# A change to a kernel

A Trainium2 kernel in raw Bass. Each change is traced through the code before it is run; then its result is given, and at the end why.

## The inputs

From the reference program:

~~~python
kernel_name = 'mk_early_fusion_embed_d1_tok_img256_r4_a2ace6'
~~~

The reference program's inputs, by name, type and shape:

~~~text
x: float32 [8, 64, 64, 64]
x_txt: int32 [8, 128]
L0_tok_Wq: float32 [64, 64]
L0_tok_bq: float32 [64]
L0_tok_Wk: float32 [64, 64]
L0_tok_bk: float32 [64]
L0_tok_Wv: float32 [64, 64]
L0_tok_bv: float32 [64]
L0_tok_Wo: float32 [64, 64]
L0_tok_bo: float32 [64]
L0_txt_shared_embedding: float32 [12504, 64]
L0_txt_hash_weights_table: float32 [25000, 2]
L0_attn_Wf: float32 [64, 512]
L0_attn_Uf: float32 [128, 512]
L0_attn_bf: float32 [512]
L0_attn_Wb: float32 [64, 512]
L0_attn_Ub: float32 [128, 512]
L0_attn_bb: float32 [512]
L0_attn_Wd: float32 [256, 512]
L0_attn_Ud: float32 [128, 512]
L0_attn_bd: float32 [512]
L0_attn_Wo: float32 [128, 64]
L0_attn_bo: float32 [64]
L0_ffn_attention_mask: float32 [8, 1, 1, 1024]
L0_ffn_wr: float32 [64, 1]
L0_ffn_br: float32 [1]
L0_ffn_w1: float32 [64, 256]
L0_ffn_b1: float32 [256]
L0_ffn_w2: float32 [256, 64]
L0_ffn_b2: float32 [64]
~~~

## The kernel

This version passes the check below. Parts that the changes do not touch are left out, as marked.

~~~python
from contextlib import ExitStack
import concourse.bass as bass
from concourse import mybir
F32 = mybir.dt.float32
F16 = mybir.dt.float16
BF16 = mybir.dt.bfloat16
I32 = mybir.dt.int32
ALU = mybir.AluOpType
ACT = mybir.ActivationFunctionType
AX = mybir.AxisListType
B, D, W = 8, 64, 64
GS, NH = 8, 8
T_IMG, T_TXT = (W // GS) ** 2, 128
T = T_IMG + T_TXT
HID = 128
PAIRS = B // 2
STRIPS = W // GS
SC = GS * B
TOK = T * B
CH_T = 16
CC = CH_T * B
CHUNKS = T // CH_T
TXT_CHUNKS = T_TXT // CH_T
IMG_CHUNKS = T_IMG // CH_T
HALF = T // 2
KEEP = max(1, int(0.5 * T)) - 1
EPS = 1e-5
HASH_P, HASH_M, HASH_IC = 100003, 12500, 4
HASH_A = (12345, 20011)
HASH_B = (6789, 54321)
VOCAB = 25000
DIGIT = 128
H_SCALE = 2.0 ** 15
U_SCALE = 2.0 ** 4
X_SCALE = 2.0 ** 12
W_SCALE = H_SCALE * U_SCALE / X_SCALE
SEED_SCALE = 2.0 ** 5
SEED_IDENT = H_SCALE * U_SCALE / SEED_SCALE
Z_ACT = 0.5 / (H_SCALE * U_SCALE)
NEG = -30000.0
ROOT_MAGIC = float(0x5f3759df)
GELU_C, GELU_S = 0.044715, 0.7978845608028654
PA = {}
# ... lines 44 to 51 left out
PA_N = _at
PA_FIRST = PA["Uf"][0]
PB = {}
# ... lines 55 to 59 left out
PB_N = _at
def build(nc, x, ids, table, hashw, packa, packb, out):
    with ExitStack() as ctx:
        def sb(name, shape, dt=F32):
            return ctx.enter_context(nc.sbuf_tensor(name, shape, dt))
        def psum(name):
            return ctx.enter_context(nc.psum_tensor(name, [128, 512], F32))
        def sem(name):
            return ctx.enter_context(nc.semaphore(name))
        ca = sb("ca", [128, PA_N])
        cb = sb("cb", [65, PB_N])
        def A(name, rows=128):
            return ca[0:rows, PA[name][0]:PA[name][1]]
        def Bc(name, rows=D):
            return cb[0:rows, PB[name][0]:PB[name][1]]
        X = sb("X", [128, 2, PAIRS * GS * W])
# ... lines 76 to 115 left out
        XK = sb("XK", [128, TOK], F16)
        XC = sb("XC", [128, TOK], F16)
        WK = sb("WK", [128, 2 * 512], F16)
        WC = sb("WC", [128, 2 * 512], F16)
        ident16 = sb("ident16", [128, 128], F16)
        Ua = sb("Ua", [128, 3 * 512], F16)
        Ul = sb("Ul", [128, 3 * 512], F16)
        Wda = sb("Wda", [128, 2 * 512], F16)
        Wdl = sb("Wdl", [128, 2 * 512], F16)
        G = [sb(f"G{d}", [128, 2, 5, B]) for d in range(2)]
        prod = [sb(f"prod{d}", [128, 2, B]) for d in range(2)]
        osc = [sb(f"osc{d}", [128, B]) for d in range(2)]
        H = [sb(f"H{d}", [128, B]) for d in range(2)]
        ha = [sb(f"ha{d}", [128, B], F16) for d in range(2)]
        hb = [sb(f"hb{d}", [128, B], F16) for d in range(2)]
        zc = sb("zc", [128, 32])
        zcs = [sb(f"zcs{p}", [128, 32], F16) for p in range(2)]
        hist = sb("hist", [128, CC])
        sq = sb("sq", [D, CC])
        cen = sb("cen", [D, CC])
        var, var_nh, rstd, rt, ru, three_half = [sb(n, [128, 1]) for n in ("var", "var_nh", "rstd", "rt", "ru", "three_half")]
        xn = sb("xn", [65, CC])
        h2 = sb("h2", [D, CC])
        wrow = sb("wrow", [128, TOK])
        usq = sb("usq", [128, 256])
# ... lines 141 to 151 left out
        keep = sb("keep", [128, CHUNKS])
        fin = sb("fin", [128, CHUNKS, D])
        zA, zB, p_small, p_a, p_b, p_x0, p_x1, p_t = [psum(n) for n in (
            "zA", "zB", "p_small", "p_a", "p_b", "p_x0", "p_x1", "p_t")]
        p_x = [p_x0, p_x1]
        s_ca, s_cl, s_cb, s_ids = sem("s_ca"), sem("s_cl"), sem("s_cb"), sem("s_ids")
        s_x = [sem("s_x0"), sem("s_x1")]
        xt_copied = [sem("xt_copied0"), sem("xt_copied1")]
        L = {n: [sem(f"s_{n}{d}") for d in range(2)] for n in (
            "zgfi zo gates ogate prod cell osc tanhc ha hfull hb".split())}
        S = {n: sem("s_" + n) for n in (
            "xr qsum qp_mm qp qm qk_mm qk score_mm score negmax exp rsum xt_mm pt_mm pt y_mm yrow yt_mm y c_mm cmask ctxv ctxb "
            "o_mm h1 wq cen sq var root bc_mm xs xk_img x_img xk_txt xc_txt x_txt hash hidx gath txt tt_mm tt_copy weights memset "
            "tsum tmean tcen tsq tvar tseed tnewton txtn tn_mm spread first_h wd lat zc zcs "
            "f_mm h2 fcen fsq cenc fvar varp vseed newton fbc xn "
            "r_mm wrow u_mm usq uin uin2 uth ug y2_mm bt at ab_mm ab wc_mm wcol equal beats pool_beats rank keep fin out"
        ).split()}
        block = ctx.enter_context(nc.Block())
        x_dram = x.rearrange("(p two) c (g w) h -> g (two c) p (w h)", two=2, w=GS)
        WEIGHTS = 23
        ROOTS = 13
        EARLY = IMG_CHUNKS - 1
        xt_bank, XT_ORDER = (p_x0, p_x1, p_a, zA), (2, 0, 1, 3)
        def xcols(tile, rows, j):
            return tile[rows, T_IMG * B:TOK].rearrange("d (t b) -> d b t", b=B)[:, 4 * j:4 * j + 4, :]
        def tn_bank(rows, j):
            return p_x[j][rows, :].rearrange("d (b t) -> d b t", b=4)
        UP, DOWN = slice(0, D), slice(D, 128)
        tcols = h1T[:, T_IMG * B:TOK].rearrange("d (t b) -> d b t", b=B)
        tc = [p_x[d][:, B:2 * B] for d in range(2)]
        z_bank = (zA, p_a)
        o_bank = (zB, p_small)
        def own(i):
            return wrow[0:HALF, i * HALF * B:(i + 1) * HALF * B].rearrange("p (t b) -> p t b", b=B)
        def rival(j, n):
            return wcol[:, 8 * j:8 * j + 8].rearrange("p (o b) -> p o b", o=1).broadcast_to([HALF, n, B])
        def tb(ap):
            return ap[:, :].rearrange("p (t b) -> p t b", b=B)
        def earlier(lo, hi):
            return A("before", HALF)[:, lo:hi].rearrange("p (t o) -> p t o", o=1).broadcast_to([HALF, hi - lo, B])
        STORE_CHUNKS = 3
        BEATS = 7
        def store(queue, c):
            k0, k1 = STORE_CHUNKS * c, STORE_CHUNKS * (c + 1)
            queue.wait_ge(S["fin"], k1)
            queue.dma_start(out[k0 * CC:k1 * CC, :].rearrange("(k p) d -> p k d", p=128),
                            fin[:, k0:k1, :]).then_inc(S["out"], 16)
        @block.sync
        def _(sp):
            def load_strip(n, s):
                sp.dma_start(X[:, s, :].rearrange("q (p n) -> q p n", p=PAIRS),
                             x_dram[bass.ds(n, 1)].rearrange("g q p n -> (g q) p n")).then_inc(s_x[s], 16)
# ... lines 204 to 218 left out
        def _(pool):
            for d in range(2):
                pool.memset(G[d][:, :, 0:4, :], 0.0).then_inc(L["gates"][d], 1)
                pool.memset(G[d][:, :, 4, :], 0.0).then_inc(L["ogate"][d], 1)
                pool.memset(ha[d][:, :], 0.0).then_inc(L["ha"][d], 1)
                pool.memset(hb[d][:, :], 0.0).then_inc(L["hb"][d], 1)
            pool.memset(three_half[:, :], 1.5).then_inc(S["memset"], 1)
            pool.memset(t_three[:, :], 1.5).then_inc(S["memset"], 1)
# ... lines 227 to 232 left out
            def h_(ins):
                done[0] += 1
                ins.then_inc(S["hash"], 1)
                pool.wait_ge(S["hash"], done[0])
            def mod(val, m):
                h_(pool.tensor_scalar(hq[:, :], val, 1.0 / m, None, ALU.mult))
                h_(pool.tensor_scalar(hm[:, :], hq[:, :], -float(m), None, ALU.mult))
                h_(pool.tensor_tensor(val, val, hm[:, :], ALU.add))
                h_(pool.tensor_scalar(hm[:, :], val, 0.0, float(m), ALU.is_lt, ALU.mult))
                h_(pool.tensor_tensor(val, val, hm[:, :], ALU.add))
                h_(pool.tensor_scalar(hm[:, :], val, float(m), -float(m), ALU.is_ge, ALU.mult))
                h_(pool.tensor_tensor(val, val, hm[:, :], ALU.add))
# ... lines 245 to 277 left out
            def w_(ins):
                wd[0] += 1
                ins.then_inc(S["weights"], 1)
            def settle():
                pool.wait_ge(S["weights"], wd[0])
            def g_block(ap, n):
                return ap.rearrange("p (n c) -> p n c", n=n)[:, :, 0:128]
            pool.wait_ge(s_cl, 16)
# ... lines 286 to 325 left out
            pool.tensor_tensor(txt[:, :, :], emb[:, 0, :, :], emb[:, 1, :, :], ALU.add).then_inc(S["txt"], 1)
            def each(ap):
                return ap[:, :].rearrange("p (b o) -> p b o", o=1).broadcast_to([128, B, D])
            pool.wait_ge(S["tsum"], 1)
            pool.tensor_scalar(tmean[:, :], tmean[:, :], 1.0 / D, None, ALU.mult).then_inc(S["tmean"], 1)
            pool.wait_ge(S["tmean"], 1)
            pool.tensor_tensor(txtn[:, :, :], txt[:, :, :], each(tmean), ALU.subtract).then_inc(S["tcen"], 1)
            pool.wait_ge(S["tcen"], 1)
            pool.tensor_tensor(txt_sq[:, :, :], txtn[:, :, :], txtn[:, :, :], ALU.mult).then_inc(S["tsq"], 1)
# ... lines 335 to 343 left out
            pool.wait_ge(S["wd"], 1)
            pool.tensor_tensor(Wdl[:, :], Wdall, Wda[:, :], ALU.subtract).then_inc(S["wd"], 1)
            def newton(k):
                pool.wait_ge(S["vseed"], k + 1)
                for r in range(3):
                    for m, (o, a, b, op) in enumerate(((rt, rstd, rstd, ALU.mult), (ru, rt, var_nh, ALU.mult),
                                                       (rt, ru, three_half, ALU.add), (rstd, rt, rstd, ALU.mult))):
                        if 4 * r + m > 0:
                            pool.wait_ge(S["newton"], k * 12 + (4 * r + m))
                        pool.tensor_tensor(o[:, :], a[:, :], b[:, :], op).then_inc(S["newton"], 1)
# ... lines 354 to 358 left out
        def _(pe):
            def mm(o, l, r, start=True, stop=True):
                return pe.matmul(o, l, r, start=start, stop=stop, skip_group_check=True)
            def pixels_out(m, s, e, first=False):
                if e == 0:
                    pe.wait_ge(S["xr"], m + 1)
                if not first:
                    pe.wait_ge(xt_copied[e], (3 - 2 * e) * m)
                for r in XT_ORDER[3 * e:3 + e]:
                    for j in range(4):
                        last = pe.transpose(xt_bank[r][:, j * 128:j * 128 + 128], Xr[:, s, r, j, :], A("ident"))
                    last.then_inc(S["xt_mm"], 1)
            def query(m):
                pe.wait_ge(S["qsum"], m + 1)
                mm(p_small[:, 0:32], A("wq"), qsum[:, bass.ds(m * 32, 32)]).then_inc(S["qp_mm"], 1)
            def query_key(m):
                pe.wait_ge(S["qm"], m + 1)
                pe.wait_ge(xt_copied[0], 3 * m + 1)
                mm(p_a[:, :], A("wk"), qm[:, :]).then_inc(S["qk_mm"], 1)
            def scores(m, s):
                pe.wait_ge(S["qk"], m + 1)
                for p in range(PAIRS):
                    for j in range(4):
                        c = (p * GS + 2 * j) * 16
                        last = mm(p_b[32 * p:32 * p + 32, j * 128:j * 128 + 128], qk[:, c:c + 32], Xr[:, s, p, j, :])
                last.then_inc(S["score_mm"], 1)
            def probs_out(n):
                pe.wait_ge(S["exp"], n + 1)
                for j in range(4):
                    last = pe.transpose(p_t[:, j * 128:j * 128 + 128], prob[:, j * 128:j * 128 + 128], A("ident"))
                last.then_inc(S["pt_mm"], 1)
            def pixel_sums(n, s, next_copied):
                pe.wait_ge(S["pt"], n + 1)
                if next_copied is not None:
                    pe.wait_ge(xt_copied[1], next_copied)
                for p in range(PAIRS):
                    for j in range(4):
                        c = (p * 4 + j) * 128
                        last = mm(zA[32 * p:32 * p + 32, j * 128:j * 128 + 128],
                                  probT[:, j * 128 + 32 * p:j * 128 + 32 * p + 32], xT[:, s, c:c + 128])
                last.then_inc(S["y_mm"], 1)
            def sums_out(n):
                pe.wait_ge(S["yrow"], n + 1)
                for j in range(4):
                    last = pe.transpose(p_t[:, j * 128:j * 128 + 128], yrow[:, j * 128:j * 128 + 128], A("ident"))
                last.then_inc(S["yt_mm"], 1)
            def context(n):
                pe.wait_ge(S["y"], n + 1)
                mm(zB[:, :], A("wv"), ysb[:, :]).then_inc(S["c_mm"], 1)
            def attn_out(n, o=zB):
                pe.wait_ge(S["ctxb"], n + 1)
                if o is p_t:
                    pe.wait_ge(S["spread"], 1)
                for e in range(2):
                    mm(o[0:D, 32 * e:32 * e + 32], A(f"wo{e}"), ctxb[:, :], start=(e == 0), stop=False)
                    last = mm(o[0:D, 32 * e:32 * e + 32], A(f"res{e}"), qsum[:, bass.ds(n * 32, 32)], start=False)
                last.then_inc(S["o_mm"], 1)
# ... lines 416 to 449 left out
            def centre(c0, c1):
                mm(p_b[:, c0 * CC:c1 * CC], Bc("center"), h1T[:, c0 * CC:c1 * CC]).then_inc(S["cen"], 1)
            def variances(c0, c1, o=p_small):
                for k in range(c0, c1):
                    last = mm(o[:, k:k + 1], sqT[:, k * CC:k * CC + CC], Bc("mean")[:, 0:1])
                last.then_inc(S["var"], 1)
            def spread_roots(c0, c1):
                for k in range(c0, c1):
                    last = mm(p_t[:, k * CC:k * CC + CC], rcol[:, k:k + 1].broadcast_to([128, 128]), A("ident"))
                last.then_inc(S["bc_mm"], 1)
            probs_out(STRIPS - 1)
# ... lines 461 to 472 left out
            for b in range(B):
                last = pe.transpose(p_x[b // 4][:, (b % 4) * 128:(b % 4) * 128 + 128],
                                    txt2[:, b, :, :].rearrange("p i d -> p (i d)"), A("ident"))
            last.then_inc(S["tn_mm"], 1)
            pe.wait_ge(S["root"], ROOTS)
            spread_roots(0, EARLY)
            def last_chunk(u):
                if u == 1:
                    attn_out(STRIPS - 1, p_t)
                elif u == 3:
                    pe.wait_ge(S["h1"], STRIPS)
                    centre(EARLY, IMG_CHUNKS)
                elif u == 5:
                    pe.wait_ge(S["sq"], 2)
                    variances(EARLY, IMG_CHUNKS, p_t)
                elif u == 13:
                    pe.wait_ge(S["root"], 2 * ROOTS)
                    spread_roots(EARLY, IMG_CHUNKS)
            def U(part, net, g):
                return part[:, net * 512 + g * 128:net * 512 + g * 128 + 128]
            def z(g, d):
                return o_bank[d][:, 0:B] if g == 3 else z_bank[d][:, g * B:g * B + B]
            def seed(rows, t):
                pe.wait_ge(L["gates"][0], t + 1)
                for part in range(2):
                    mm(zA[:, 0:24], ident16[:, :], rows(part)[:, 0:24], start=(part == 0))
                pe.wait_ge(L["ogate"][0], t + 1)
                for part in range(2):
                    mm(zB[:, 0:B], ident16[:, :], rows(part)[:, 24:32], start=(part == 0))
            def inputs(d, t):
                token = t if d == 0 else -t + (T - 1)
                cols = bass.ds(token * B, B)
                pe.wait_ge(L["gates"][d], t + 1)
                for g in range(4):
                    if g == 3:
                        pe.wait_ge(L["ogate"][d], t + 1)
                    w = slice(d * 512 + g * 128, d * 512 + g * 128 + 128)
                    mm(z(g, d), WK[:, w], XK[:, cols], start=(g in (0, 3)))
                    mm(z(g, d), WC[:, w], XC[:, cols], start=False)
            def recur(d, net, t):
                def high(g):
                    for part in (Ua, Ul):
                        mm(z(g, d), U(part, net, g), ha[d][:, :], start=False)
                def low(g):
                    return mm(z(g, d), U(Ua, net, g), hb[d][:, :], start=False)
                pe.wait_ge(L["ha"][d], t + 1)
                for g in range(4):
                    high(g)
                pe.wait_ge(L["hb"][d], t + 1)
                for g in range(3):
                    last = low(g)
                last.then_inc(L["zgfi"][d], 1)
                low(3).then_inc(L["zo"][d], 1)
            def enc_body(c, ahead, extra=None):
                for u in range(CH_T):
                    t = c * CH_T + u
                    recur(0, 0, t)
                    inputs(1, t)
                    if extra is not None:
                        extra(u)
                    recur(1, 1, t)
                    if ahead or u < CH_T - 1:
                        inputs(0, c * CH_T + (u + 1))
            pe.wait_ge(S["weights"], WEIGHTS)
            pe.wait_ge(S["memset"], 5)
# ... lines 538 to 542 left out
            with pe.Fori(1, CHUNKS - 1) as c:
                enc_body(c, True)
            enc_body(CHUNKS - 1, False)
            for d in range(2):
                pe.wait_ge(L["ha"][d], T + 1)
                pe.wait_ge(L["hb"][d], T + 1)
            pe.wait_ge(S["wd"], 2)
            for g in range(4):
                for d in range(2):
                    c = slice(d * 512 + g * 128, d * 512 + g * 128 + 128)
                    for part, state in ((Wda, ha), (Wdl, ha), (Wda, hb)):
                        last = mm(p_t[:, 8 * g:8 * g + 8], part[:, c], state[d][:, :],
                                  start=(g == 0 and d == 0 and part is Wda and state is ha))
            last.then_inc(S["lat"], 1)
            pe.wait_ge(S["zcs"], 2)
            def mlp(u, k):
                if u == 1:
                    mm(p_t[0:D, 0:CC], A("Wo"), hist[:, :]).then_inc(S["f_mm"], 1)
                elif u == 2:
                    pe.wait_ge(S["h2"], k + 1)
                    mm(p_small[:, 0:CC], Bc("center"), h2[:, :]).then_inc(S["fcen"], 1)
                elif u == 3:
                    pe.wait_ge(S["fsq"], k + 1)
                    mm(p_a[:, 0:1], sq[:, :], Bc("mean")[:, 0:1]).then_inc(S["fvar"], 1)
                elif u == 6:
                    pe.wait_ge(S["newton"], 12 * k + 12)
                    mm(p_a[:, CC:2 * CC], rstd[:, :].broadcast_to([128, 128]), A("ident")).then_inc(S["fbc"], 1)
                elif u in (7, 8):
                    h = u - 7
                    pe.wait_ge(S["xn"], k + 1)
                    mm(p_b[:, h * 128:h * 128 + 128], Bc("w1", 65)[:, h * 128:h * 128 + 128], xn[:, :]).then_inc(S["u_mm"], 1)
                elif u == 9:
                    mm(p_a[:, 256:256 + CC], Bc("wr", 65), xn[:, :]).then_inc(S["r_mm"], 1)
                elif u == 11:
                    pe.wait_ge(S["ug"], k + 1)
                    mm(p_x1[:, 0:CC], A("w2a"), ug[:, 0:128], stop=False)
                elif u == 12:
                    mm(p_x1[:, 0:CC], A("w2b"), ug[:, 128:256], start=False).then_inc(S["y2_mm"], 1)
                elif u == 13:
                    pe.wait_ge(S["bt"], k + 1)
                    pe.wait_ge(S["at"], k + 1)
                    pe.transpose(p_x1[:, CC:2 * CC], parts[:, :], A("ident")).then_inc(S["ab_mm"], 1)
            def dec_body(k, behind, extra={}):
                for u in range(CH_T):
                    seed(lambda part: zcs[part][:, :], k * CH_T + (T + u))
                    if behind:
                        mlp(u, k - 1)
                    if u in extra:
                        extra[u]()
                    recur(0, 2, k * CH_T + (T + u))
            rivals = wrow[0:1, :].rearrange("p (h t b) -> p h t b", h=2, b=B)
            def rival_weights(hf):
                pe.wait_ge(S["wrow"], CHUNKS // 2 * (hf + 1))
                for b in range(B):
                    last = pe.transpose(p_t[0:HALF, 256 + 8 * hf + b:256 + 8 * hf + b + 1], rivals[:, hf, :, b],
                                        A("ident", 1)[:, 0:1])
                last.then_inc(S["wc_mm"], 1)
            dec_body(0, False)
            with pe.Fori(1, CHUNKS - 1) as k:
                dec_body(k, True)
            dec_body(CHUNKS - 1, True, {4: lambda: rival_weights(0)})
            pe.wait_ge(L["hb"][0], 2 * T + 1)
            for u in range(CH_T):
                mlp(u, CHUNKS - 1)
                if u == 10:
# ... lines 608 to 611 left out
            for k in range(CHUNKS):
                ih, c = k // (CHUNKS // 2), (k % (CHUNKS // 2)) * CC
                for m, part in enumerate((beats[0][ih], beats[1][ih], tie[ih])):
                    last = mm(p_small[:, k:k + 1], part[:, c:c + CC], ones16[:, 0:1], start=(k == 0 and m == 0))
            last.then_inc(S["rank"], 1)
        @block.scalar
        def _(act):
            def regroup(m, s, loads):
                act.wait_ge(s_x[s], 16 * loads)
                for p in range(PAIRS):
                    last = act.copy(Xr[:, s, p, :, :].rearrange("q j (w c) -> q j w c", c=16),
                                    Xv[s][:, p, :, :].rearrange("q w (j c) -> q j w c", c=16))
                last.then_inc(S["xr"], 1)
            def pixels(m, s, r):
                act.wait_ge(S["xt_mm"], 4 * m + (XT_ORDER.index(r) + 1))
                act.copy(xT[:, s, r * 512:r * 512 + 512], xt_bank[r][:, :]).then_inc(xt_copied[0], 1)
            def query_key(m):
                act.wait_ge(S["qk_mm"], m + 1)
                act.copy(qk[:, :], p_a[:, :]).then_inc(S["qk"], 1)
            def exps(m):
                act.wait_ge(S["negmax"], m + 1)
                for j in range(4):
                    c = j * 128
                    last = act.activation(prob[:, c:c + 128], score[:, c:c + 128], ACT.Exp, bias=negmax[:, j:j + 1],
                                          accum_out=esum[:, j:j + 1])
                last.then_inc(S["exp"], 1)
            def probs(n):
                act.wait_ge(S["pt_mm"], n + 1)
                act.copy(probT[:, :], p_t[:, :]).then_inc(S["pt"], 1)
            def sums(n):
                act.wait_ge(S["y_mm"], n + 1)
                act.wait_ge(S["rsum"], n + 1)
                for j in range(4):
                    last = act.activation(yrow[:, j * 128:j * 128 + 128], zA[:, j * 128:j * 128 + 128], ACT.Copy,
                                          scale=rsum[:, j:j + 1])
                last.then_inc(S["yrow"], 1)
            def sums_by_token(n):
                act.wait_ge(S["yt_mm"], n + 1)
                act.copy(ysb[:, :].rearrange("q (p j c) -> q j p c", p=PAIRS, j=4),
                         p_t[:, :].rearrange("q (j p c) -> q j p c", p=PAIRS, j=4)).then_inc(S["y"], 1)
            def strips(n, u, loads, last):
                pixels(n + 1, 1 - u, 0)
                pixels(n + 1, 1 - u, 1)
                probs(n)
                query_key(n + 1)
                if not last:
                    regroup(n + 2, u, loads)
                sums(n)
                sums_by_token(n)
                if not last:
                    pixels(n + 2, u, 2)
                exps(n + 1)
# ... lines 664 to 671 left out
            with act.Fori(0, STRIPS // 2 - 1) as i:
                for u in range(2):
                    strips(2 * i + u, u, i + 2, False)
            strips(STRIPS - 2, 0, 0, True)
            def squares(q, c0, c1):
                act.wait_ge(S["cen"], q)
                act.activation(sqT[:, c0 * CC:c1 * CC], p_b[0:D, c0 * CC:c1 * CC], ACT.Square).then_inc(S["sq"], 1)
            def roots(q, c0, c1):
                act.wait_ge(S["bc_mm"], q)
                act.copy(spread[:, c0 * CC:c1 * CC], p_t[:, c0 * CC:c1 * CC]).then_inc(S["spread"], 1)
            def image_high(q, c0, c1):
                act.wait_ge(S["xs"], q)
                act.copy(XK[:, c0 * CC:c1 * CC], xs[:, c0 * CC:c1 * CC]).then_inc(S["xk_img"], 1)
# ... lines 685 to 690 left out
            act.wait_ge(S["tn_mm"], 1)
            act.activation(xcols(XK, slice(0, 128), 1), tn_bank(slice(0, 128), 1), ACT.Copy, scale=X_SCALE).then_inc(S["xk_txt"], 1)
            roots(1, 0, EARLY)
            act.wait_ge(S["xc_txt"], 1)
            act.activation(xcols(XK, slice(0, 128), 0), tn_bank(slice(0, 128), 0), ACT.Copy, scale=X_SCALE).then_inc(S["xk_txt"], 1)
            image_high(1, 0, EARLY)
            def last_chunk(u):
                if u == 3:
                    squares(2, EARLY, IMG_CHUNKS)
                elif u == 13:
                    roots(2, EARLY, IMG_CHUNKS)
                elif u == 14:
                    image_high(2, EARLY, IMG_CHUNKS)
            def step(d, t, par):
                act.wait_ge(L["zgfi"][d], t + 1)
                act.activation(G[d][:, par, 1:4, :], z_bank[d][:, 0:3 * B].rearrange("p (g b) -> p g b", g=3), ACT.Tanh,
                               scale=Z_ACT).then_inc(L["gates"][d], 1)
                act.wait_ge(L["zo"][d], t + 1)
                act.activation(G[d][:, par, 4, :], o_bank[d][:, 0:B], ACT.Tanh, scale=Z_ACT).then_inc(L["ogate"][d], 1)
                act.wait_ge(L["cell"][d], t + 1)
                act.activation(tc[d], G[d][:, 1 - par, 0, :], ACT.Tanh, scale=0.5).then_inc(L["tanhc"][d], 1)
            def enc_body(c, extra=None):
                for u in range(CH_T):
                    for d in range(2):
                        step(d, c * CH_T + u, u % 2)
                    if extra is not None:
                        extra(u)
            enc_body(0, last_chunk)
            with act.Fori(1, CHUNKS) as c:
                enc_body(c)
            def mlp(u, k):
                if u == 1:
                    act.wait_ge(S["fcen"], k + 1)
                    act.activation(sq[:, :], p_small[0:D, 0:CC], ACT.Square).then_inc(S["fsq"], 1)
                    act.copy(cen[:, :], p_small[0:D, 0:CC]).then_inc(S["cenc"], 1)
                elif u == 7:
                    act.wait_ge(S["u_mm"], 2 * k + 2)
                    act.activation(usq[:, :], p_b[:, 0:256], ACT.Square).then_inc(S["usq"], 1)
                elif u == 8:
                    act.wait_ge(S["r_mm"], k + 1)
                    act.copy(wrow[:, bass.ds(k * CC, CC)], p_a[:, 256:256 + CC]).then_inc(S["wrow"], 1)
                elif u == 9:
                    act.wait_ge(S["uin2"], k + 1)
                    act.activation(uth[:, :], uin2[:, :], ACT.Tanh, scale=GELU_S).then_inc(S["uth"], 1)
                elif u == 12:
                    act.wait_ge(S["ab_mm"], k + 1)
                    act.copy(ab[:, bass.ds(k * 128, 128)], p_x1[:, CC:2 * CC]).then_inc(S["ab"], 1)
            def dec_body(k, behind):
                for u in range(CH_T):
                    step(0, k * CH_T + (T + u), u % 2)
                    if behind:
                        mlp(u, k - 1)
            dec_body(0, False)
            with act.Fori(1, CHUNKS) as k:
                dec_body(k, True)
            for u in range(CH_T):
                mlp(u, CHUNKS - 1)
            store(act, 1)
            store(act, 3)
        @block.vector
        def _(v):
            hm_b = A("headmask").rearrange("p (o m) -> p o m", o=1).broadcast_to([128, 32, 16])
            def group_sums(m, s, loads):
                v.wait_ge(s_x[s], 16 * loads)
                for p in range(PAIRS):
                    last = v.tensor_reduce(qsum[:, bass.ds(m * 32 + p * GS, GS)],
                                           Xv[s][:, p, :, :].rearrange("q w (g c) -> q g w c", c=GS), AX.XY, ALU.add)
                last.then_inc(S["qsum"], 1)
            def pixels(m, s, r):
                v.wait_ge(S["xt_mm"], 4 * m + (XT_ORDER.index(r) + 1))
                v.tensor_copy(xT[:, s, r * 512:r * 512 + 512], xt_bank[r][:, :]).then_inc(xt_copied[1], 1)
            def query(m):
                v.wait_ge(S["qp_mm"], m + 1)
                v.tensor_scalar(qp[:, :], p_small[:, 0:32], A("bq"), float(D // NH) ** -0.5, ALU.add,
                                ALU.mult).then_inc(S["qp"], 1)
                v.wait_ge(S["qp"], m + 1)
                v.tensor_tensor(qm[:, :].rearrange("p (n m) -> p n m", m=16),
                                qp[:, :].rearrange("p (n o) -> p n o", o=1).broadcast_to([128, 32, 16]), hm_b,
                                ALU.mult).then_inc(S["qm"], 1)
            def maxima(m):
                v.wait_ge(S["score_mm"], m + 1)
                v.tensor_tensor(score[:, :], p_b[:, :], A("groupmask"), ALU.add).then_inc(S["score"], 1)
                v.wait_ge(S["score"], m + 1)
                v.tensor_reduce(negmax[:, :], score[:, :].rearrange("p (j m) -> p j m", j=4), AX.X, ALU.max,
                                negate=True).then_inc(S["negmax"], 1)
            def recips(m):
                v.wait_ge(S["exp"], m + 1)
                v.reciprocal(rsum[:, :], esum[:, :]).then_inc(S["rsum"], 1)
            def context_own(n):
                v.wait_ge(S["c_mm"], n + 1)
                v.tensor_tensor(cmask[:, :].rearrange("p (n m) -> p n m", m=16),
                                zB[:, :].rearrange("p (n m) -> p n m", m=16), hm_b, ALU.mult).then_inc(S["cmask"], 1)
            def context(n):
                v.wait_ge(S["cmask"], n + 1)
                v.tensor_reduce(ctxv[:, :], cmask[:, :].rearrange("p (n m) -> p n m", m=16), AX.X,
                                ALU.add).then_inc(S["ctxv"], 1)
                v.wait_ge(S["ctxv"], n + 1)
                v.tensor_scalar(ctxb[:, :], ctxv[:, :], A("bv"), None, ALU.add).then_inc(S["ctxb"], 1)
            def tokens(n, o=zB):
                v.wait_ge(S["o_mm"], n + 1)
                v.tensor_scalar(h1T[:, bass.ds(n * SC, SC)].rearrange("d (g p e) -> d e p g", p=PAIRS, e=2),
                                o[0:D, 0:64].rearrange("d (e p g) -> d e p g", e=2, p=PAIRS),
                                Bc("bo"), None, ALU.add).then_inc(S["h1"], 1)
# ... lines 794 to 821 left out
            def text_variances():
                v.wait_ge(S["tsq"], 1)
                v.tensor_reduce(tvar[:, :], txt_sq[:, :, :], AX.X, ALU.add).then_inc(S["tvar"], 1)
                v.wait_ge(S["tvar"], 1)
                v.tensor_scalar(tvar[:, :], tvar[:, :], 1.0 / D, EPS, ALU.mult, ALU.add).then_inc(S["tvar"], 1)
                v.wait_ge(S["tvar"], 2)
                v.tensor_scalar(tr2[:, :].bitcast(I32), tvar[:, :].bitcast(I32), 1, None,
                                ALU.logical_shift_right).then_inc(S["tvar"], 1)
                v.tensor_scalar(tv_nh[:, :], tvar[:, :], -0.5, None, ALU.mult)
                v.wait_ge(S["tvar"], 3)
                v.tensor_scalar(troot[:, :].bitcast(I32), tr2[:, :].bitcast(I32), -1.0, ROOT_MAGIC, ALU.mult,
                                ALU.add).then_inc(S["tseed"], 1)
# ... lines 834 to 839 left out
            def r_(ins):
                rd[0] += 1
                ins.then_inc(S["root"], 1)
            def root():
                v.wait_ge(S["root"], rd[0])
            def root_guess(q, c0, c1, o=p_small):
                c = slice(c0, c1)
                v.wait_ge(S["var"], q)
                r_(v.tensor_scalar(vcol[:, c], o[:, c], EPS, None, ALU.add))
                r_(v.tensor_scalar(vhalf[:, c], o[:, c], EPS, -0.5, ALU.add, ALU.mult))
                root()
                r_(v.tensor_scalar(rtmp[:, c].bitcast(I32), vcol[:, c].bitcast(I32), 1, None, ALU.logical_shift_right))
                root()
                r_(v.tensor_scalar(rcol[:, c].bitcast(I32), rtmp[:, c].bitcast(I32), -1.0, ROOT_MAGIC, ALU.mult, ALU.add))
                root()
            def root_better(c0, c1):
                c = slice(c0, c1)
                r_(v.tensor_tensor(rtmp[:, c], rcol[:, c], rcol[:, c], ALU.mult))
                root()
                r_(v.tensor_tensor(rtmp[:, c], rtmp[:, c], vhalf[:, c], ALU.mult))
                root()
                r_(v.scalar_tensor_tensor(rcol[:, c], rtmp[:, c], 1.5, rcol[:, c], ALU.add, ALU.mult))
                root()
            def normalised(q, c0, c1):
                c = slice(c0 * CC, c1 * CC)
                v.wait_ge(S["spread"], q)
                v.scalar_tensor_tensor(xs[:, c], p_b[:, c], X_SCALE, spread[:, c], ALU.mult, ALU.mult).then_inc(S["xs"], 1)
            def image_low(q, c0, c1):
                c = slice(c0 * CC, c1 * CC)
                v.wait_ge(S["xs"], q)
                v.tensor_copy(XC[UP, c], xs[UP, c])
                v.wait_ge(S["xk_img"], q)
                v.tensor_tensor(XK[DOWN, c], xs[DOWN, c], XK[DOWN, c], ALU.subtract).then_inc(S["x_img"], 1)
            def text_copy(j):
                if j == 1:
                    v.wait_ge(S["xk_txt"], 1)
                return v.tensor_scalar(xcols(XC, UP, j), tn_bank(UP, j), X_SCALE, None, ALU.mult)
            def text_low(j):
                v.wait_ge(S["xk_txt"], 2 - j)
                v.scalar_tensor_tensor(xcols(XK, DOWN, j), tn_bank(DOWN, j), X_SCALE, xcols(XK, DOWN, j), ALU.mult,
                                       ALU.subtract).then_inc(S["x_txt"], 1)
            root_guess(1, 0, EARLY)
            for _ in range(3):
# ... lines 883 to 893 left out
            def last_chunk(u):
                if u == 1:
                    tokens(STRIPS - 1, p_t)
                elif u == 5:
                    root_guess(2, EARLY, IMG_CHUNKS, p_t)
                elif u in (6, 7, 8):
                    root_better(EARLY, IMG_CHUNKS)
                elif u == 14:
                    normalised(2, EARLY, IMG_CHUNKS)
                elif u == 15:
                    image_low(2, EARLY, IMG_CHUNKS)
            def products(d, t, par):
                v.wait_ge(L["gates"][d], t + 2)
                v.scalar_tensor_tensor(prod[d][:, :, :], G[d][:, par, 2:4, :], 1.0, G[d][:, par, 0:2, :], ALU.add,
                                       ALU.mult).then_inc(L["prod"][d], 1)
            def cell(d, t, par):
                v.wait_ge(L["prod"][d], t + 1)
                v.scalar_tensor_tensor(G[d][:, 1 - par, 0, :], prod[d][:, 0, :], 0.5, prod[d][:, 1, :], ALU.mult,
                                       ALU.add).then_inc(L["cell"][d], 1)
            def scaled_o(d, t, par):
                v.wait_ge(L["ogate"][d], t + 2)
                v.tensor_scalar(osc[d][:, :], G[d][:, par, 4, :], 1.0, 0.5 * H_SCALE, ALU.add,
                                ALU.mult).then_inc(L["osc"][d], 1)
            def state_high(d, t, h_out):
                v.wait_ge(L["tanhc"][d], t + 1)
                v.wait_ge(L["osc"][d], t + 1)
                v.tensor_tensor(ha[d][:, :], osc[d][:, :], tc[d], ALU.mult).then_inc(L["ha"][d], 1)
                v.tensor_tensor(h_out, osc[d][:, :], tc[d], ALU.mult).then_inc(L["hfull"][d], 1)
            def state_low(d, t, h_out):
                v.wait_ge(L["hfull"][d], t + 1)
                v.tensor_tensor(hb[d][:, :], h_out, ha[d][:, :], ALU.subtract).then_inc(L["hb"][d], 1)
            def enc_body(c, ahead, extra=None):
                for u in range(CH_T):
                    t, par = c * CH_T + u, u % 2
                    state_high(0, t, H[0][:, :])
                    products(1, t, par)
                    state_low(0, t, H[0][:, :])
                    cell(1, t, par)
                    scaled_o(1, t, par)
                    if extra is not None:
                        extra(u)
                    state_high(1, t, H[1][:, :])
                    if ahead or u < CH_T - 1:
                        products(0, c * CH_T + (u + 1), 1 - par)
                    state_low(1, t, H[1][:, :])
                    if ahead or u < CH_T - 1:
                        cell(0, c * CH_T + (u + 1), 1 - par)
                        scaled_o(0, c * CH_T + (u + 1), 1 - par)
            products(0, 0, 0)
            cell(0, 0, 0)
            scaled_o(0, 0, 0)
            enc_body(0, True, last_chunk)
            with v.Fori(1, CHUNKS - 1) as c:
                enc_body(c, True)
            enc_body(CHUNKS - 1, False)
            v.wait_ge(S["lat"], 1)
            v.scalar_tensor_tensor(zc[:, :].rearrange("p (g b) -> p g b", g=4), p_t[:, 0:32].rearrange("p (g b) -> p g b", g=4),
                                   SEED_SCALE / (H_SCALE * U_SCALE),
                                   A("bd").rearrange("p (g o) -> p g o", o=1).broadcast_to([128, 4, B]), ALU.mult,
                                   ALU.add).then_inc(S["zc"], 1)
            v.memset(G[0][:, 0, 0, :], 0.0).then_inc(S["zc"], 1)
            v.memset(ha[0][:, :], 0.0).then_inc(S["zc"], 1)
            v.memset(hb[0][:, :], 0.0).then_inc(S["zc"], 1)
            v.wait_ge(S["zc"], 4)
            v.tensor_copy(zcs[0][:, :], zc[:, :]).then_inc(S["zcs"], 1)
            v.wait_ge(S["zcs"], 1)
            v.tensor_tensor(zcs[1][:, :], zc[:, :], zcs[0][:, :], ALU.subtract).then_inc(S["zcs"], 1)
            def mlp(u, k):
                if u == 0:
                    v.wait_ge(S["f_mm"], k + 1)
                    v.scalar_tensor_tensor(h2[:, :], p_t[0:D, 0:CC], Bc("boA"), h1T[:, bass.ds(k * CC, CC)], ALU.add,
                                           ALU.add).then_inc(S["h2"], 1)
                elif u == 2:
                    v.wait_ge(S["fvar"], k + 1)
                    v.tensor_scalar(var[:, :], p_a[:, 0:1], EPS, None, ALU.add).then_inc(S["varp"], 1)
                    v.tensor_scalar(var_nh[:, :], p_a[:, 0:1], EPS, -0.5, ALU.add, ALU.mult)
                    v.wait_ge(S["varp"], 2 * k + 1)
                    v.tensor_scalar(ru[:, :].bitcast(I32), var[:, :].bitcast(I32), 1, None,
                                    ALU.logical_shift_right).then_inc(S["varp"], 1)
                    v.wait_ge(S["varp"], 2 * k + 2)
                    v.tensor_scalar(rstd[:, :].bitcast(I32), ru[:, :].bitcast(I32), -1.0, ROOT_MAGIC, ALU.mult,
                                    ALU.add).then_inc(S["vseed"], 1)
                elif u == 5:
                    v.wait_ge(S["fbc"], k + 1)
                    v.wait_ge(S["cenc"], k + 1)
                    v.tensor_tensor(xn[0:D, :], p_a[0:D, CC:2 * CC], cen[:, :], ALU.mult).then_inc(S["xn"], 1)
                elif u == 6:
                    v.wait_ge(S["xn"], k + 1)
                    v.tensor_tensor(parts[0:D, :], h2[:, :], xn[0:D, :], ALU.add).then_inc(S["at"], 1)
                elif u == 7:
                    v.wait_ge(S["usq"], k + 1)
                    v.tensor_scalar(uin[:, :], usq[:, :], GELU_C, 1.0, ALU.mult, ALU.add).then_inc(S["uin"], 1)
                elif u == 8:
                    v.wait_ge(S["uin"], k + 1)
                    v.tensor_tensor(uin2[:, :], uin[:, :], p_b[:, 0:256], ALU.mult).then_inc(S["uin2"], 1)
                elif u == 9:
                    v.wait_ge(S["uth"], k + 1)
                    v.scalar_tensor_tensor(ug[:, :], uth[:, :], 1.0, p_b[:, 0:256], ALU.add, ALU.mult).then_inc(S["ug"], 1)
                elif u == 11:
                    v.wait_ge(S["y2_mm"], k + 1)
                    v.wait_ge(S["wrow"], k + 1)
                    v.scalar_tensor_tensor(parts[D:128, :], p_x1[D:128, 0:CC], A("b2")[D:128, :],
                                           wrow[D:128, bass.ds(k * CC, CC)], ALU.add, ALU.mult).then_inc(S["bt"], 1)
            def dec_body(k, behind, extra=None):
                for u in range(CH_T):
                    t, h_out = k * CH_T + (T + u), H[0][:, :] if u == 0 else hist[:, u * B:u * B + B]
                    products(0, t, u % 2)
                    cell(0, t, u % 2)
                    scaled_o(0, t, u % 2)
                    state_high(0, t, h_out)
                    state_low(0, t, h_out)
                    if behind:
                        mlp(u, k - 1)
                    if u == 1:
                        v.tensor_copy(hist[:, 0:B], H[0][:, :]).then_inc(S["first_h"], 1)
                    if extra is not None:
                        extra(u)
            def rival_columns(hf):
                v.wait_ge(S["wc_mm"], hf + 1)
                v.tensor_copy(wcol[:, 8 * hf:8 * hf + 8], p_t[0:HALF, 256 + 8 * hf:256 + 8 * hf + 8]).then_inc(S["wcol"], 1)
            def compare(dst, i, j, op, lo=0, hi=HALF):
                return v.tensor_tensor(tb(dst)[:, lo:hi, :], own(i)[:, lo:hi, :],
                                       rival(j, hi - lo), op)
            def ties(j, lo=0, hi=HALF):
                return v.tensor_tensor(tb(tie[j])[:, lo:hi, :], tb(equal[j])[:, lo:hi, :], earlier(lo, hi), ALU.mult)
            def first_half_ranks(u):
                mid = HALF // 2
# ... lines 1021 to 1030 left out
                elif u in (14, 15):
                    h = u - 14
                    v.wait_ge(S["equal"], 2)
                    ties(0, mid * h, mid * (h + 1)).then_inc(S["beats"], 1)
            dec_body(0, False)
            with v.Fori(1, CHUNKS - 1) as k:
                dec_body(k, True)
            dec_body(CHUNKS - 1, True, first_half_ranks)
            for u in range(CH_T):
                mlp(u, CHUNKS - 1)
                if u == 9:
# ... lines 1042 to 1054 left out
def kernel(**inputs):
# ... lines 1056 to 1061 left out
    def put(name, val):
        val = np.asarray(val, f)
        pa[:val.shape[0], PA[name][0]:PA[name][1]] = val
    def putb(name, val):
        val = np.asarray(val, f)
        pb[:val.shape[0], PB[name][0]:PB[name][1]] = val
    def diagonal(m):
        z = np.zeros((128, 128), f)
        z[:64, :64] = m
        z[64:, 64:] = m
        return z
    def gates(m):
        m = m.reshape(m.shape[0], 4, HID)
        return np.concatenate([m[:, k] for k in (2, 1, 0, 3)], axis=1)
    def twice(v):
        return np.concatenate([v, v])[:, None]
# ... lines 1078 to 1104 left out
    putb("center", np.tile(np.eye(D) - 1.0 / D, 2))
# ... lines 1106 to 1124 left out
    aps = [nc.dram_tensor(n, a.shape, mybir.dt.from_np(a.dtype), kind="ExternalInput").ap() for n, a in arrays.items()]
    out = nc.dram_tensor("out", (TOK, D), F32, kind="ExternalOutput").ap()
# ... lines 1127 to 1131 left out
~~~

## The check

Each version is built for the chip and then run in the instruction-level simulator with its race detector on. The run must end, and the outputs must be finite and agree with the reference within bounds. A version can fail by a data race, a semaphore race, a deadlock, NaN or inf, wrong values, a read of memory that it has not written, or a refusal by the build. The simulator fills memory that was never written with NaN and refuses most reads of bytes that still belong to an earlier tile. The race detector takes semaphore waits and drains, with what follows from them, as order. Queue order serves between TensorE's matmuls and transposes, except in the row-tile case below; on another engine it does not order a compute instruction's write after an earlier compute instruction's read, whatever the distance. It also counts as data races, when nothing orders them, two engines on one PSUM bank and 32-partition quadrant, reads included; two matmuls from different row tiles of one tiling mode into one bank and quadrant; and two Pool instructions in which different Q7 cores both read or both write the same 16 partitions, the cores being counted from each operand's start partition. A wait on an engine's compute instruction covers its earlier compute instructions. Most reads of SBUF or PSUM bytes last written under another tensor's name are refused, padding included.

## Change 1, to the kernel above

~~~diff
--- before.py
+++ after.py
@@ -128,6 +128,8 @@
         H = [sb(f"H{d}", [128, B]) for d in range(2)]
         ha = [sb(f"ha{d}", [128, B], F16) for d in range(2)]
         hb = [sb(f"hb{d}", [128, B], F16) for d in range(2)]
+        dec_sub = sb("dec_sub", [128, 3 * B], F16)
+        dec_out = sb("dec_out", [128, 3 * B], F16)
         zc = sb("zc", [128, 32])
         zcs = [sb(f"zcs{p}", [128, 32], F16) for p in range(2)]
         hist = sb("hist", [128, CC])
@@ -158,7 +160,7 @@
         s_x = [sem("s_x0"), sem("s_x1")]
         xt_copied = [sem("xt_copied0"), sem("xt_copied1")]
         L = {n: [sem(f"s_{n}{d}") for d in range(2)] for n in (
-            "zgfi zo gates ogate prod cell osc tanhc ha hfull hb".split())}
+            "zgfi zo gates ogate o_psum prod cell osc tanhc ha hfull hb".split())}
         S = {n: sem("s_" + n) for n in (
             "xr qsum qp_mm qp qm qk_mm qk score_mm score negmax exp rsum xt_mm pt_mm pt y_mm yrow yt_mm y c_mm cmask ctxv ctxb "
             "o_mm h1 wq cen sq var root bc_mm xs xk_img x_img xk_txt xc_txt x_txt hash hidx gath txt tt_mm tt_copy weights memset "
@@ -179,8 +181,13 @@
         UP, DOWN = slice(0, D), slice(D, 128)
         tcols = h1T[:, T_IMG * B:TOK].rearrange("d (t b) -> d b t", b=B)
         tc = [p_x[d][:, B:2 * B] for d in range(2)]
+        dec_mul = p_x[0][:, 2 * B:5 * B]
         z_bank = (zA, p_a)
         o_bank = (zB, p_small)
+        def third(ap, k):
+            return ap.rearrange("p (b k) -> p b k", k=3)[:, :, k]
+        dec_o, dec_tc = third(dec_mul, 1), third(dec_mul, 2)
+        dec_ha, dec_hb = third(dec_sub[:, :], 2), third(dec_out[:, :], 2)
         def own(i):
             return wrow[0:HALF, i * HALF * B:(i + 1) * HALF * B].rearrange("p (t b) -> p t b", b=B)
         def rival(j, n):
@@ -497,6 +504,7 @@
                 for part in range(2):
                     mm(zA[:, 0:24], ident16[:, :], rows(part)[:, 0:24], start=(part == 0))
                 pe.wait_ge(L["ogate"][0], t + 1)
+                pe.wait_ge(L["o_psum"][0], t - T + 1)
                 for part in range(2):
                     mm(zB[:, 0:B], ident16[:, :], rows(part)[:, 24:32], start=(part == 0))
             def inputs(d, t):
@@ -509,12 +517,12 @@
                     w = slice(d * 512 + g * 128, d * 512 + g * 128 + 128)
                     mm(z(g, d), WK[:, w], XK[:, cols], start=(g in (0, 3)))
                     mm(z(g, d), WC[:, w], XC[:, cols], start=False)
-            def recur(d, net, t):
+            def recur(d, net, t, h_high=None, h_low=None):
                 def high(g):
                     for part in (Ua, Ul):
-                        mm(z(g, d), U(part, net, g), ha[d][:, :], start=False)
+                        mm(z(g, d), U(part, net, g), ha[d][:, :] if h_high is None else h_high, start=False)
                 def low(g):
-                    return mm(z(g, d), U(Ua, net, g), hb[d][:, :], start=False)
+                    return mm(z(g, d), U(Ua, net, g), hb[d][:, :] if h_low is None else h_low, start=False)
                 pe.wait_ge(L["ha"][d], t + 1)
                 for g in range(4):
                     high(g)
@@ -557,6 +565,7 @@
             pe.wait_ge(S["zcs"], 2)
             def mlp(u, k):
                 if u == 1:
+                    pe.wait_ge(L["hfull"][0], CH_T * k + (T + CH_T))
                     mm(p_t[0:D, 0:CC], A("Wo"), hist[:, :]).then_inc(S["f_mm"], 1)
                 elif u == 2:
                     pe.wait_ge(S["h2"], k + 1)
@@ -589,7 +598,7 @@
                         mlp(u, k - 1)
                     if u in extra:
                         extra[u]()
-                    recur(0, 2, k * CH_T + (T + u))
+                    recur(0, 2, k * CH_T + (T + u), dec_ha, dec_hb)
             rivals = wrow[0:1, :].rearrange("p (h t b) -> p h t b", h=2, b=B)
             def rival_weights(hf):
                 pe.wait_ge(S["wrow"], CHUNKS // 2 * (hf + 1))
@@ -701,14 +710,16 @@
                     roots(2, EARLY, IMG_CHUNKS)
                 elif u == 14:
                     image_high(2, EARLY, IMG_CHUNKS)
-            def step(d, t, par):
+            def step(d, t, par, out=None):
                 act.wait_ge(L["zgfi"][d], t + 1)
                 act.activation(G[d][:, par, 1:4, :], z_bank[d][:, 0:3 * B].rearrange("p (g b) -> p g b", g=3), ACT.Tanh,
                                scale=Z_ACT).then_inc(L["gates"][d], 1)
                 act.wait_ge(L["zo"][d], t + 1)
                 act.activation(G[d][:, par, 4, :], o_bank[d][:, 0:B], ACT.Tanh, scale=Z_ACT).then_inc(L["ogate"][d], 1)
+                if out is not None:
+                    act.activation(dec_o, o_bank[d][:, 0:B], ACT.Tanh, scale=Z_ACT).then_inc(L["o_psum"][d], 1)
                 act.wait_ge(L["cell"][d], t + 1)
-                act.activation(tc[d], G[d][:, 1 - par, 0, :], ACT.Tanh, scale=0.5).then_inc(L["tanhc"][d], 1)
+                act.activation(tc[d] if out is None else out, G[d][:, 1 - par, 0, :], ACT.Tanh, scale=0.5).then_inc(L["tanhc"][d], 1)
             def enc_body(c, extra=None):
                 for u in range(CH_T):
                     for d in range(2):
@@ -737,7 +748,7 @@
                     act.copy(ab[:, bass.ds(k * 128, 128)], p_x1[:, CC:2 * CC]).then_inc(S["ab"], 1)
             def dec_body(k, behind):
                 for u in range(CH_T):
-                    step(0, k * CH_T + (T + u), u % 2)
+                    step(0, k * CH_T + (T + u), u % 2, dec_tc)
                     if behind:
                         mlp(u, k - 1)
             dec_body(0, False)
@@ -922,6 +933,13 @@
             def state_low(d, t, h_out):
                 v.wait_ge(L["hfull"][d], t + 1)
                 v.tensor_tensor(hb[d][:, :], h_out, ha[d][:, :], ALU.subtract).then_inc(L["hb"][d], 1)
+            def decoder_state(t, h_out):
+                v.wait_ge(L["tanhc"][0], t + 1)
+                v.wait_ge(L["osc"][0], t + 1)
+                v.tensor_tensor(dec_ha, osc[0][:, :], dec_tc, ALU.mult).then_inc(L["ha"][0], 1)
+                v.wait_ge(L["ha"][0], t + 2)
+                v.tensor_tensor_scan(dec_out[:, :], dec_mul, dec_sub[:, :], 0.0, ALU.mult, ALU.subtract).then_inc(L["hb"][0], 1)
+                v.tensor_tensor(h_out, osc[0][:, :], dec_tc, ALU.mult).then_inc(L["hfull"][0], 1)
             def enc_body(c, ahead, extra=None):
                 for u in range(CH_T):
                     t, par = c * CH_T + u, u % 2
@@ -952,9 +970,12 @@
                                    A("bd").rearrange("p (g o) -> p g o", o=1).broadcast_to([128, 4, B]), ALU.mult,
                                    ALU.add).then_inc(S["zc"], 1)
             v.memset(G[0][:, 0, 0, :], 0.0).then_inc(S["zc"], 1)
-            v.memset(ha[0][:, :], 0.0).then_inc(S["zc"], 1)
-            v.memset(hb[0][:, :], 0.0).then_inc(S["zc"], 1)
-            v.wait_ge(S["zc"], 4)
+            v.memset(dec_ha, 0.0).then_inc(S["zc"], 1)
+            v.memset(dec_out[:, :], 0.0).then_inc(S["zc"], 1)
+            v.memset(third(dec_sub[:, :], 0), -0.5 * H_SCALE).then_inc(S["zc"], 1)
+            v.memset(third(dec_sub[:, :], 1), -0.5 * H_SCALE).then_inc(S["zc"], 1)
+            v.memset(dec_mul, 0.0).then_inc(S["zc"], 1)
+            v.wait_ge(S["zc"], 7)
             v.tensor_copy(zcs[0][:, :], zc[:, :]).then_inc(S["zcs"], 1)
             v.wait_ge(S["zcs"], 1)
             v.tensor_tensor(zcs[1][:, :], zc[:, :], zcs[0][:, :], ALU.subtract).then_inc(S["zcs"], 1)
@@ -1000,8 +1021,7 @@
                     products(0, t, u % 2)
                     cell(0, t, u % 2)
                     scaled_o(0, t, u % 2)
-                    state_high(0, t, h_out)
-                    state_low(0, t, h_out)
+                    decoder_state(t, h_out)
                     if behind:
                         mlp(u, k - 1)
                     if u == 1:
~~~

### Trace

1. The diff in order.
   - Two SBUF tensors, `dec_sub` and `dec_out`, [128, 24] fp16.
   - A new pair of semaphores, `L["o_psum"]`.
   - `dec_mul` = `p_x0` columns 16:40, with `third` views `dec_o` (k=1), `dec_tc` (k=2), `dec_ha` (`dec_sub`, k=2) and `dec_hb` (`dec_out`, k=2).
   - `seed` gains `pe.wait_ge(L["o_psum"][0], t - T + 1)`.
   - `recur` takes optional moving operands, and the decoder passes `dec_ha` and `dec_hb`.
   - PE `mlp` at u == 1 waits on `hfull`.
   - ACT `step` gains `out`: when it is given, a second Tanh writes `dec_o` and increments `o_psum`, and the cell Tanh goes to `out`.
   - ACT `dec_body` passes `dec_tc`.
   - New Vector `decoder_state`.
   - The memsets before the decoder change, and the `zc` wait goes from 4 to 7.
   - Vector `dec_body` calls `decoder_state` in place of `state_high` and `state_low`.

2. Space and views. The two tensors add 48 bytes each per partition, 96 in all before padding, which is small growth. `dec_mul` is 24 fp32 columns inside one 2 KiB bank. The views have 8 elements at step 3, the last at index 23, so they stay inside the tensors.

3. Does the scan compute the right thing? The recurrence is state = mul * state - sub.
   - For each b, k=0 has mul 0 and sub -16384, giving 16384.
   - k=1 has mul = tanh(o), giving 16384 * tanh(o) + 16384, which equals `osc`.
   - k=2 has mul = tanh(c) and sub = `ha`, giving h - ha.
   - The next b starts with mul 0, which discards the finite state.
   - The fp16 output holds 16384 and values up to 32768, both in range. Scaling by a power of two changes no rounding. The values hold.

4. Operand legality. The scan has one PSUM input (`dec_mul`, fp32) and one SBUF input, within the Trainium skill's PSUM page, which allows a VectorE instruction one tensor input from PSUM. The ACT writes to `dec_o` and `dec_tc` are fp32. The strided fp16 moving operands are in SBUF, starting at partition 0. Nothing here is refused by a printed rule.

5. Initial contents. `zc` receives one increment each from the scalar_tensor_tensor, the G memset, `dec_ha`, `dec_out`, the two `dec_sub` thirds and `dec_mul`: 7, matching `wait_ge(S["zc"], 7)`. The PE waits `S["zcs"]` at 2 before the decoder, which follows that wait. Every byte of `dec_sub`, `dec_out` and `dec_mul` is written before its first read. The `dec_mul` memset follows `lat`, hence the last encoder readers of `tc[0]`, and ACT's last access there is covered by `tanhc`.

6. Counts of `ha`, `hb` and `hfull`. After the encoder `ha[0]` and `hb[0]` stand at 1 + T = 193, with T = 64 + 128 = 192. `recur` at t=192 waits for 193, which is met. `decoder_state(192)` brings `ha` to 194, and its own wait is t + 2 = 194, which is met. `hfull[0]` is 192 after the encoder, and PE `mlp(1, 0)` waits for 192 + 16 = 208, reached after sixteen decoder steps. The middle chunk k=5 waits for 288, reached at the end of chunk 5. These close.

7. Count of `o_psum`. Its only printed increment is `act.activation(dec_o, ...).then_inc(L["o_psum"][d], 1)`, under `if out is not None`.
   - The encoder calls `step(d, c * CH_T + u, u % 2)` with no `out`, so the encoder adds nothing.
   - The Pool start-up increments `gates`, `ogate`, `ha` and `hb` once each, but the diff adds no such increment for `o_psum`. As the name is new, an unchanged line that names it would have had no key to use.
   - The value on entry to the decoder is therefore 0.

8. What does the first `seed` ask for? `dec_body(0, False)` at u=0 calls `seed(..., 0 * 16 + (192 + 0))`, so t=192.
   - `gates[0]` must reach 193: memset 1 plus 192 steps, met.
   - `ogate[0]` must reach 193: met in the same way.
   - `o_psum[0]` must reach 192 - 192 + 1 = 1, while it holds 0.
   The `+ 1` fits semaphores that carry an initial memset increment. `o_psum` carries none, so before `seed(t)` only t - T increments can exist.

9. Can the increment come from anywhere while the PE waits? The ACT write of `dec_o` for t=192 stands after `act.wait_ge(L["zgfi"][0], 193)` and `act.wait_ge(L["zo"][0], 193)`.
   - In the encoder `zgfi[0]` and `zo[0]` were incremented 192 times each. The 193rd increments come from `recur(0, 2, 192, ...)`.
   - That call follows `seed` in the PE stream. The blocked wait sits before the two `zB` matmuls of `seed`, and `recur` comes after them.
   - The PE waits for ACT's `o_psum`, and ACT waits for the PE's `zgfi`. The Vector engine stops too, as `products(0, 192, 0)` needs `gates` at 194.
   The cycle is closed on every schedule. Later trips, such as t=193 asking for 2 with 1 present, would show the same offset.

10. Remaining places. The new `h_out` product reads `dec_tc` in bank `p_x0` after the scan, and the scan's `hb` increment is already enough for the PE.
    - ACT at t+1 writes `dec_o` in that bank after `zo`, which follows `hb` but not `hfull`. The `cell` wait, which would cover the product, comes only afterwards.
    - That leaves ACT writing and Vector reading one bank and quadrant unordered, which the Trainium skill's PSUM page lists as a collision.
    - It needs decoder step t=193, which is never reached.
    - The rewrite of `osc` at t+1 is ordered, because `cell` waits for `prod`, which comes after the product on the same engine.

11. Did anything fail before the decoder? The encoder calls leave `h_high`, `h_low` and `out` at None, so their accesses and counts are as before. The memsets of step 5 are ordered.

12. Weighing. The wait in `seed` is unmet at the very first decoder token on every schedule. The bank race of step 10 lies one decoder step beyond it and cannot occur first. The forecast is a standstill: the PE at `o_psum` >= 1, ACT at `zgfi` >= 193.

Verdict before the run: it deadlocks (chance of passing: 2 in 100).

### Result

The version deadlocked.

~~~text
DeadlockException: Deadlock detected!
simulate(): machine quiescent with 53 timeline(s) still parked — deadlock:
  core 0 I-348: parked on SemWait { wait: SyncWait { sync_type: semaphore, id: 199, ant_name: Some("s_vseed"), wait_mode: sem_ge_reg, wait_value: None, wait_reg: Some("Pool_tmp_345") }, receive_overhead_ns: 35 }
  core 0 I-3501: parked on SemWait { wait: SyncWait { sync_type: semaphore, id: 116, ant_name: Some("s_o_psum0"), wait_mode: sem_ge_imm, wait_value: Some(1), wait_reg: None }, receive_overhead_ns: 29 }
~~~

## Trying a fix

Steps 7 to 9 found it: `s_o_psum0` is parked at 1 because `seed` adds one to a count starting at 0; `s_vseed` on the Pool side is downstream. The repair needs `t - T`, and also order for the step 10 race, via `hfull` on ACT.

~~~diff
--- before.py
+++ after.py
@@ -505,5 +505,5 @@
                     mm(zA[:, 0:24], ident16[:, :], rows(part)[:, 0:24], start=(part == 0))
                 pe.wait_ge(L["ogate"][0], t + 1)
-                pe.wait_ge(L["o_psum"][0], t - T + 1)
+                pe.wait_ge(L["o_psum"][0], t - T)
                 for part in range(2):
                     mm(zB[:, 0:B], ident16[:, :], rows(part)[:, 24:32], start=(part == 0))
@@ -718,4 +718,5 @@
                 act.activation(G[d][:, par, 4, :], o_bank[d][:, 0:B], ACT.Tanh, scale=Z_ACT).then_inc(L["ogate"][d], 1)
                 if out is not None:
+                    act.wait_ge(L["hfull"][d], t)
                     act.activation(dec_o, o_bank[d][:, 0:B], ACT.Tanh, scale=Z_ACT).then_inc(L["o_psum"][d], 1)
                 act.wait_ge(L["cell"][d], t + 1)
~~~

`seed` now asks for exactly the `t - T` earlier `dec_o` reads of `zB`: 0 at t=192, 1 at t=193. The ACT wait asks for `hfull` at t, which is 192 after the encoder and thereafter includes the previous token's product, so the `p_x0` accesses are ordered. That product needs only the earlier `tanhc`, so no new cycle forms. No space is added. The scan and the strided moving operands have yet to run, which keeps some risk. Chance of passing: 85 in 100.

The patched version passed the check.

The run confirms that the `t - T` count and the rest of the decoder pass; the patched version was not run on a chip. It cures the standstill. The `hfull` wait was not tested alone, so step 10's race rests on the code. It gives up the overlap of ACT's `dec_o` Tanh with the previous `h_out` product. "needs only the earlier `tanhc`" is too narrow: `decoder_state` also waits for `osc` and `ha`. Both are incremented by earlier Vector instructions, so the conclusion that no new cycle forms stands.

## Why change 1 failed

The rule comes from the code: a wait passes only if enough increments to reach its count come without depending on that wait. Before the change, the `ogate` wait in `seed` protected `zB`: it covered ACT's one read of the bank, and its extra count was supplied by Pool's start-up memset. A chip would hang too, as the only increment depends on the blocked PE stream.

The trace in hindsight. The forecast was right. Steps 7 to 9 decided it, and the result confirms the semaphore and the value. Step 10's second fault was not run, since the stop came first. The patched version does not have it: `act.wait_ge(L["hfull"][d], t)` asks for 193 at t = 193, and that increment belongs to the previous token's `h_out` product.

To carry over. When a wait on a new semaphore is added, count the increments that can come without passing that wait, start-up increments included, and compare them with the count it asks for, beginning at its first trip. A `+ 1` that fits semaphores with a start-up increment does not fit one without.
